# A change to a kernel

A Trainium2 kernel in Tile for eight cores. Each change is traced through the code before it is run; then its result is given, and at the end why.

## The inputs

From the reference program:

~~~python
kernel_name = 'mk_flamingo_gated_d1_seqx_r4_a2100c'
~~~

The reference program's inputs, by name, type and shape, before any split over the cores:

~~~text
x: bfloat16 [32, 128, 512]
ctx_512: bfloat16 [32, 128, 128]
g_xattn: bfloat16 [1]
g_ffn: bfloat16 [1]
L0_ffn_Wr: bfloat16 [512, 7]
L0_ffn_br: bfloat16 [7]
L0_ffn_gate_bias: bfloat16 [7]
L0_ffn_Wup: bfloat16 [7, 512, 512]
L0_ffn_bup: bfloat16 [7, 512]
L0_ffn_Wgate: bfloat16 [7, 512, 512]
L0_ffn_bgate: bfloat16 [7, 512]
L0_ffn_Wdown: bfloat16 [7, 512, 512]
L0_ffn_bdown: bfloat16 [7, 512]
L0_ffn_Wsu: bfloat16 [512, 512]
L0_ffn_bsu: bfloat16 [512]
L0_ffn_Wsg: bfloat16 [512, 512]
L0_ffn_bsg: bfloat16 [512]
L0_ffn_Wsd: bfloat16 [512, 512]
L0_ffn_bsd: bfloat16 [512]
~~~

## The kernel

This version passes the check below.

~~~python
from contextlib import ExitStack
import concourse.bass as bass
import concourse.tile as tile
from concourse import dve_ops, mybir
from concourse.libnrt import PhysicalAddress, logical_to_physical_core_id
from concourse.replica_groups import get_dma_mask_from_physical
F32 = mybir.dt.float32
BF16 = mybir.dt.bfloat16
I32 = mybir.dt.int32
U32 = mybir.dt.uint32
U16 = mybir.dt.uint16
ACTF = mybir.ActivationFunctionType
ALU = mybir.AluOpType
AX = mybir.AxisListType
NB = 4
E = 7
def input_shard_spec():
    ax = ("core_a", "core_b", "hbm")
    return {"x": (ax, None, None), "ctx_512": (ax, None, None)}
STORES = {
    (0, 0): [(1, 2, 3), (4, 5), (6, 7)],
    (0, 1): [(1, 2, 3), (4, 5), (6, 7)],
    (1, 0): [(1, 2), (3, 4), (5, 6, 7)],
    (1, 1): [(1, 2, 3), (4, 5, 6, 7)],
}
KLIM = 200.0
UW = 258
PE_TAIL = 4
def rsqrt(nc, pool, var, n, tag, res):
    v = pool.tile([128, n], F32, name=f"rs_v{tag}")
    y = pool.tile([128, n], F32, name=f"rs_y{tag}")
    t = pool.tile([128, n], F32, name=f"rs_t{tag}")
    res.append(y)
    nc.vector.tensor_scalar(out=v[:], in0=var, scalar1=1e-5, scalar2=None, op0=ALU.add)
    yield
    nc.vector.tensor_scalar(
        out=y[:].bitcast(I32), in0=v[:].bitcast(I32), scalar1=1, scalar2=None, op0=ALU.logical_shift_right
    )
    yield
    nc.vector.tensor_scalar(
        out=y[:].bitcast(I32), in0=y[:].bitcast(I32), scalar1=-1.0, scalar2=float(0x5F3759DF), op0=ALU.mult, op1=ALU.add
    )
    for _ in range(2):
        yield
        nc.vector.tensor_tensor(out=t[:], in0=y[:], in1=y[:], op=ALU.mult)
        yield
        nc.vector.scalar_tensor_tensor(out=t[:], in0=t[:], scalar=-0.5, in1=v[:], op0=ALU.mult, op1=ALU.mult)
        yield
        nc.vector.scalar_tensor_tensor(out=y[:], in0=t[:], scalar=1.5, in1=y[:], op0=ALU.add, op1=ALU.mult)
    yield
def rsqrt_pool(nc, pool, var, n, tag, mhalf):
    y = pool.tile([128, n], F32, name=f"rp{tag}")
    nc.gpsimd.tensor_scalar(out=y[:], in0=var, scalar1=1e-5, scalar2=None, op0=ALU.add)
    nc.gpsimd.tensor_tensor(out=y[:], in0=y[:], in1=mhalf[:, 0:n], op=ALU.pow)
    return y
def drain(*gens):
    gens = list(gens)
    while gens:
        for g in list(gens):
            if next(g, gens) is gens:
                gens.remove(g)
def kernel(tc: tile.TileContext, ins: dict, outs: list) -> None:
    nc = tc.nc
    x, ctx = ins["x"], ins["ctx_512"]
    out = outs[0]
    with ExitStack() as st:
        const = st.enter_context(tc.tile_pool(name="const", bufs=1))
        wpool = st.enter_context(tc.tile_pool(name="w", bufs=1))
        small = st.enter_context(tc.tile_pool(name="small", bufs=2))
        psp = st.enter_context(tc.tile_pool(name="psp", bufs=1, space=bass.MemoryType.PSUM))
        work = st.enter_context(tc.tile_pool(name="work", bufs=2))
        def pt(shape, dt, name):
            return psp.tile(shape, dt, name=name, tag="pt", bufs=2)
        def pbig(shape, name):
            return psp.tile(shape, F32, name=name, tag="big", bufs=2)
        def pfree(shape, dt, name):
            return psp.tile(shape, dt, name=name, tag="acc0", bufs=1)
        def pacc(name):
            return [psp.tile([128, 512], F32, name=f"{name}_{t}", tag=f"acc{t}", bufs=1) for t in range(2)]
        mhalf = const.tile([128, 2], F32, name="mhalf")
        nc.gpsimd.memset(mhalf[:], -0.5)
        call = const.tile([128, NB, 128], BF16, name="call")
        nc.sync.dma_start(out=call[:], in_=ctx[:, :, :].rearrange("b t d -> t b d"))
        xs = []
        for b in range(NB):
            xt = const.tile([128, 512], BF16, name=f"x{b}")
            (nc.scalar if b % 2 == 0 else nc.sync).dma_start(out=xt[:], in_=x[b])
            xs.append(xt)
        gts = const.tile([128, 2], BF16, name="gts")
        rb = const.tile([128, 2, 8], BF16, name="rb")
        nc.gpsimd.memset(rb[:], -1.0e30)
        wr = const.tile([128, 4, 8], BF16, name="wr")
        bst = const.tile([64, 128], BF16, name="bst")
        bdn = const.tile([128, 512], BF16, name="bdn")
        nc.gpsimd.memset(wr[:], 0.0)
        nc.sync.dma_start(out=gts[:, 0:1], in_=ins["g_xattn"][:].partition_broadcast(128))
        nc.sync.dma_start(out=gts[:, 1:2], in_=ins["g_ffn"][:].partition_broadcast(128))
        nc.sync.dma_start(out=wr[:, :, 0:E], in_=ins["L0_ffn_Wr"][:, :].rearrange("(k p) e -> p k e", p=128))
        nc.sync.dma_start(out=rb[:, 0, 0:E], in_=ins["L0_ffn_br"][:].partition_broadcast(128))
        nc.sync.dma_start(out=rb[:, 1, 0:E], in_=ins["L0_ffn_gate_bias"][:].partition_broadcast(128))
        W = {}
        def load_w(key, ap):
            t = wpool.tile([128, 4, 512], BF16, name=f"w_{key[0]}_{key[1]}")
            nc.sync.dma_start(out=t[:], in_=ap.rearrange("(k p) n -> p k n", p=128))
            W[key] = t
        load_w(("u", 7), ins["L0_ffn_Wsu"][:, :])
        load_w(("g", 7), ins["L0_ffn_Wsg"][:, :])
        load_w(("d", 7), ins["L0_ffn_Wsd"][:, :])
        for e in range(E):
            load_w(("u", e), ins["L0_ffn_Wup"][e])
            load_w(("g", e), ins["L0_ffn_Wgate"][e])
            load_w(("d", e), ins["L0_ffn_Wdown"][e])
        onesb = const.tile([128, 256], BF16, name="onesb")
        nc.vector.memset(onesb[:], 1.0)
        ident = const.tile([128, 128], BF16, name="ident")
        nc.gpsimd.affine_select(
            out=ident[:], in_=onesb[:, 0:128], pattern=[[-1, 128]], compare_op=ALU.is_equal, fill=0.0, base=0,
            channel_multiplier=1)
        xnp, cp, vvs = [], [], []
        for b in range(NB):
            t = const.tile([128, 8, 32], BF16, name=f"cp{b}")
            nc.gpsimd.memset(t[:], 1.0)
            cp.append(t)
            t = const.tile([128, 2, 4, 4, 32], BF16, name=f"xnp{b}")
            nc.vector.memset(t[:], 0.0)
            xnp.append(t)
        tg = const.tile([128, 2], F32, name="tg")
        for b in range(NB):
            vvs.append(const.tile([128, 8, 17], BF16, name=f"vv{b}"))
        for b in range(NB):
            nc.gpsimd.tensor_copy(cp[b][:, :, 0:16], call[:, b, :].rearrange("p (k d) -> p k d", d=16))
        def make_vv(b):
            nc.gpsimd.memset(vvs[b][:], 1.0)
            nc.gpsimd.tensor_scalar(
                out=vvs[b][:, :, 0:16], in0=call[:, b, :].rearrange("p (k d) -> p k d", d=16), scalar1=tg[:, 0:1],
                scalar2=None, op0=ALU.mult)
        ub = const.tile([128, 128], BF16, name="ub")
        bT = const.tile([128, 64], F32, name="bT")
        sel = const.tile([128, E, 128], BF16, name="sel")
        ys = [const.tile([128, 2, 512], BF16, name=f"ys{i}") for i in range(3)]
        idx = [const.tile([128, 2, 2], I32, name=f"idx{g}") for g in range(2)]
        eoff = const.tile([128, 8], F32, name="eoff")
        ggs = [const.tile([128, 4, 256], BF16, name=f"gg{i}") for i in range(3)]
        x1s = [const.tile([128, 2, 512], F32, name=f"x1_{g}") for g in range(2)]
        xns = [const.tile([128, 2, 512], BF16, name=f"xn_{g}") for g in range(2)]
        xTs = [const.tile([128, 4, 256], BF16, name=f"xT{g}") for g in range(2)]
        posm = [const.tile([128, 2, 8], F32, name=f"posm{g}") for g in range(2)]
        wpb = [const.tile([128, 2, 128], BF16, name=f"wpb{g}") for g in range(2)]
        wpT = [const.tile([128, 2, 128], BF16, name=f"wpT{g}") for g in range(2)]
        cnts = [const.tile([128, 8, 2], I32, name=f"cnt{g}") for g in range(2)]
        dummy = const.tile([128, 1], F32, name="dummy")
        iota8 = const.tile([128, 8], I32, name="iota8")
        iota256 = const.tile([128, 256], BF16, name="iota256")
        slot = const.tile([128, 2], F32, name="slot")
        def pool_constants():
            nc.gpsimd.memset(bdn[:], 0.0)
            nc.gpsimd.dma_start(out=bst[0:28, :], in_=ins["L0_ffn_bup"][:, :].rearrange("e (k p) -> (e k) p", p=128))
            nc.gpsimd.dma_start(out=bst[28:32, :], in_=ins["L0_ffn_bsu"][:].rearrange("(k p) -> k p", p=128))
            nc.gpsimd.dma_start(out=bst[32:60, :], in_=ins["L0_ffn_bgate"][:, :].rearrange("e (k p) -> (e k) p", p=128))
            nc.gpsimd.dma_start(out=bst[60:64, :], in_=ins["L0_ffn_bsg"][:].rearrange("(k p) -> k p", p=128))
            nc.gpsimd.dma_start(out=bdn[0:7, :], in_=ins["L0_ffn_bdown"][:, :])
            nc.gpsimd.dma_start(out=bdn[7:8, :], in_=ins["L0_ffn_bsd"][:].rearrange("(o h) -> o h", o=1))
            for t, pat, cm in ((iota8, [[1, 8]], 0), (iota256, [[1, 256]], 0), (slot, [[128, 2]], 1)):
                nc.gpsimd.iota(t[:], pattern=pat, base=0, channel_multiplier=cm, allow_small_or_imprecise_dtypes=True)
            nc.gpsimd.affine_select(
                out=ub[:], in_=onesb[:, 0:128], pattern=[[1, 128]], compare_op=ALU.is_gt, fill=0.0, base=0,
                channel_multiplier=-1)
            nc.gpsimd.affine_select(
                out=ub[:], in_=ub[:], pattern=[[1, 128]], compare_op=ALU.not_equal, fill=-1024.0, base=0,
                channel_multiplier=-1)
        rb2 = const.tile([128, 8], F32, name="rb2")
        def middle_constants():
            nc.gpsimd.tensor_tensor(out=rb2[:], in0=rb[:, 0, :], in1=rb[:, 1, :], op=ALU.add)
            for g in range(2):
                nc.gpsimd.memset(wpb[g][:], 0.0)
                nc.gpsimd.memset(wpb[g][:, :, 7:8], 1.0)
            nc.gpsimd.memset(ggs[0][:], 0.0)
        def late_constants():
            for t in ggs[1:]:
                nc.gpsimd.memset(t[:], 0.0)
            nc.gpsimd.iota(eoff[:], pattern=[[256, 8]], base=0, channel_multiplier=0, allow_small_or_imprecise_dtypes=True)
            for t in ys:
                nc.gpsimd.memset(t[:], 0.0)
            nc.gpsimd.memset(sel[:], 1.0)
            nc.gpsimd.affine_select(
                out=sel[:], in_=sel[:], pattern=[[-1, E], [0, 128]], compare_op=ALU.is_equal, fill=0.0, base=-8,
                channel_multiplier=1)
            for g in range(2):
                nc.gpsimd.dma_start(
                    out=yrows[g][7 * 256 : 7 * 256 + 1, :], in_=ys[0][0:1, 0:1, :].rearrange("p a b -> p (a b)"))
        yrows = [nc.dram_tensor(f"yrows{g}", [7 * 256 + 1, 512], BF16) for g in range(2)]
        mvs = {}
        rs = {}
        def bn(b, pool, tag=""):
            bs = small.tile([128, 6], F32, name="bs", bufs=4)
            nc.vector.bn_stats(bs[:], xs[b][:])
            return bs
        def aggr(b, bs, mv):
            nc.vector.bn_aggr(mv[:, b % mv.shape[1], :], bs[:])
        def ln1(b, dst, mv, r, ss=(0, 1)):
            k = b % mv.shape[1]
            j = k % r.shape[1]
            for s in ss:
                nc.vector.tensor_scalar(
                    out=dst[:, s, :, :, 0:16].rearrange("p g k d -> p k g d"),
                    in0=xs[b][:, s * 256 : s * 256 + 256].rearrange("p (k g d) -> p k g d", g=4, d=16),
                    scalar1=mv[:, k, 0:1], scalar2=r[:, j : j + 1], op0=ALU.subtract, op1=ALU.mult,
                )
        kTs = [const.tile([128, 8, 128], BF16, name=f"kT{b}") for b in range(3)]
        qTs = [const.tile([128, 2, 4, 128], BF16, name=f"qT{b}") for b in range(2)]
        kTs, qTs = kTs + kTs[0:1], qTs * 2
        nc.vector.memset(kTs[0][:], 0.0)
        nc.gpsimd.memset(kTs[1][:], 0.0)
        def k_pe(b):
            pk = pt([128, 2, 128], BF16, "pk")
            for s in range(2):
                nc.tensor.transpose(pk[:, s, :], cp[b][:, s * 4 : s * 4 + 4, :].rearrange("p k d -> p (k d)"), ident[:])
            return pk
        def k_out(eng, dst, pk):
            for j in range(4):
                r = slice(32 * j, 32 * j + 32)
                eng(dst[r].rearrange("p (s j) t -> p s j t", j=4)[:, :, j, :], pk[r])
        def q_pe(b, xq):
            pq = pt([128, 2, 4, 128], BF16, "pq")
            for s in range(2):
                for g in range(4):
                    nc.tensor.transpose(pq[:, s, g, :], xq[:, s, g].rearrange("p k d -> p (k d)"), ident[:])
            return pq
        def slow_maxima():
            scratch = work.tile([128, 3, 1024], BF16, name="scratch", tag="P")
            nc.vector.memset(scratch[:], 0.0)
            xq = scratch[:, 0, :].rearrange("p (s g k d) -> p s g k d", s=2, g=4, k=4)
            kx = scratch[:, 1, :].rearrange("p (k t) -> p k t", k=8)
            qx = scratch[:, 2, :].rearrange("p (s g t) -> p s g t", s=2, g=4)
            mv = small.tile([128, NB, 2], F32, name="mvs")
            for b in range(NB):
                aggr(b, bn(b, small), mv)
            r = []
            drain(rsqrt(nc, small, mv[:, :, 1], NB, "s", r))
            for b in range(NB):
                ln1(b, xq, mv, r[0])
                pk = k_pe(b)
                k_out(nc.vector.tensor_copy, kx, pk)
                pq = q_pe(b, xq)
                nc.vector.tensor_copy(qx, pq[:])
                for s in range(2):
                    mneg = small.tile([128, 4, 4], F32, name="mneg")
                    for j in range(4):
                        ps = pt([128, 4, 128], F32, "ps")
                        for g in range(4):
                            nc.tensor.matmul(
                                ps[:, g, :], lhsT=qx[:, s, g, :], rhs=kx[:, s * 4 + j, :], start=True, stop=True)
                        nc.vector.tensor_reduce(out=mneg[:, :, j], in_=ps[:], axis=AX.X, op=ALU.max)
                    nc.vector.tensor_scalar(
                        out=xnp[b][:, s, :, :, 16], in0=mneg[:], scalar1=-1.0, scalar2=None, op0=ALU.mult)
        Ps = [None] * NB
        def score(b, q):
            s, jp = q // 2, q % 2
            if q == 0:
                Ps[b] = work.tile([128, 8, 512], BF16, name="P", tag="P")
            sc = pbig([128, 2, 512], "sc")
            for jj in range(2):
                j = jp * 2 + jj
                nc.tensor.matmul(
                    sc[:, jj, :], lhsT=kTs[b][:, s * 4 + j, :],
                    rhs=qTs[b][:, s].rearrange("p g t -> p (g t)"), start=True, stop=True,
                )
            k0 = s * 4 + jp * 2
            nc.scalar.activation(Ps[b][:, k0 : k0 + 2, :], sc[:], ACTF.Exp, scale=0.25)
        pos_ = {}
        pa = pacc("po")
        def keep_clock(n):
            for i in range(n):
                nc.tensor.matmul(
                    pa[i % 2][:, 272:512], lhsT=onesb[:, 0:128], rhs=onesb[:, 0:240], start=True, stop=True)
        def values(b, ks=range(8)):
            pos_[b] = po = [t[:, 0:272].rearrange("p (h d) -> p h d", d=17) for t in pa]
            for k in ks:
                for g in range(4):
                    nc.tensor.matmul(
                        po[k // 4][:, (k % 4) * 4 + g, :], lhsT=Ps[b][:, k, g * 128 : (g + 1) * 128],
                        rhs=vvs[b][:, k, :], start=True, stop=True,
                    )
        aos = {}
        def g_norm(b):
            po = pos_[b]
            rec = small.tile([128, 2, 16], F32, name="rec")
            for f in range(2):
                nc.vector.reciprocal(rec[:, f], po[f][:, :, 16])
            yield
            aos[b] = ao = work.tile([128, 512], F32, name="ao", tag="ao")
            for f in range(2):
                nc.vector.tensor_tensor(
                    out=ao[:, f * 256 : f * 256 + 256].rearrange("p (h d) -> p h d", d=16),
                    in0=po[f][:, :, 0:16], in1=rec[:, f].unsqueeze(2).to_broadcast([128, 16, 16]), op=ALU.mult)
            yield
        def x1_add(b, eng):
            eng.tensor_tensor(out=x1s[b // 2][:, b % 2, :], in0=aos[b][:], in1=xs[b][:], op=ALU.add)
        def ln2_stats(b):
            g, t = b // 2, b % 2
            x1 = x1s[g][:, t, :]
            mv2 = small.tile([128, 2], F32, name="mv2")
            bs2 = small.tile([128, 6], F32, name="bs2")
            nc.vector.bn_stats(bs2[:], x1)
            nc.vector.bn_aggr(mv2[:], bs2[:])
            return mv2, rsqrt_pool(nc, small, mv2[:, 1:2], 1, "b", mhalf)
        def ln2_apply(b, mv2, r):
            g, t = b // 2, b % 2
            nc.vector.tensor_scalar(
                out=xns[g][:, t, :], in0=x1s[g][:, t, :], scalar1=mv2[:, 0:1], scalar2=r[:], op0=ALU.subtract,
                op1=ALU.mult)
        def g_ln2_pair(g, lag):
            mv2 = small.tile([128, 2, 2], F32, name="mv2p")
            for t in range(2):
                nc.vector.tensor_tensor(
                    out=x1s[g][:, t, :], in0=aos[2 * g + t][:], in1=xs[2 * g + t][:], op=ALU.add)
                yield
            bs2 = [small.tile([128, 6], F32, name="bs2") for _ in range(2)]
            for t in range(2):
                nc.vector.bn_stats(bs2[t][:], x1s[g][:, t, :])
                yield
            for t in range(2):
                nc.vector.bn_aggr(mv2[:, t, :], bs2[t][:])
            yield
            r = rsqrt_pool(nc, small, mv2[:, :, 1], 2, "p", mhalf)
            yield "pause" if lag else None
            for t in range(2):
                nc.vector.tensor_scalar(
                    out=xns[g][:, t, :], in0=x1s[g][:, t, :], scalar1=mv2[:, t, 0:1], scalar2=r[:, t : t + 1],
                    op0=ALU.subtract, op1=ALU.mult)
                yield
        def g_ln2_t2(g):
            yield "pause"
            px = pfree([128, 2, 4, 128], BF16, "px2")
            for t in range(2):
                for k in range(4):
                    nc.tensor.transpose(px[:, t, k, :], xns[g][:, t, k * 128 : (k + 1) * 128], ident[:])
            yield "pause"
            nc.vector.tensor_copy(
                xTs[g][:].rearrange("p k (t c) -> p k t c", t=2), px[:].rearrange("p t k c -> p k t c"))
            yield "pause"
        def g_ln2_t(b, lag=0):
            g, t = b // 2, b % 2
            xT, xn2 = xTs[g], xns[g][:, t, :]
            px = pt([128, 4, 128], BF16, "px")
            for k in range(4):
                nc.tensor.transpose(px[:, k, :], xn2[:, k * 128 : (k + 1) * 128], ident[:])
            yield "pause" if lag else None
            nc.vector.tensor_copy(xT[:, :, t * 128 : (t + 1) * 128], px[:])
            yield "pause" if lag else None
        def g_router(g, lag=0):
            xT = xTs[g]
            pp_tile = pfree if lag else pt
            pg = pp_tile([128, 2, 8], F32, "pg")
            for t in range(2):
                for k in range(4):
                    nc.tensor.matmul(
                        pg[:, t, :], lhsT=xT[:, k, t * 128 : (t + 1) * 128], rhs=wr[:, k, :],
                        start=(k == 0), stop=(k == 3),
                    )
            yield "pause" if lag else None
            gate = small.tile([128, 2, 8], F32, name="gate")
            bg = small.tile([128, 2, 8], F32, name="bg")
            nc.vector.tensor_tensor(
                out=gate[:], in0=pg[:], in1=rb[:, 0:1, :].to_broadcast([128, 2, 8]), op=ALU.add)
            nc.vector.tensor_tensor(
                out=bg[:], in0=pg[:], in1=rb2[:].unsqueeze(1).to_broadcast([128, 2, 8]), op=ALU.add)
            yield
            mx = small.tile([128, 2, 8], F32, name="mx")
            mi = small.tile([128, 2, 8], U32, name="mi")
            for t in range(2):
                nc.vector.max(out=mx[:, t, :], in_=bg[:, t, :])
            yield
            for t in range(2):
                nc.vector.max_index(out=mi[:, t, :], in_max=mx[:, t, :], in_values=bg[:, t, :])
            yield
            oh = small.tile([128, 2, 2, 8], F32, name="oh")
            nc.vector.tensor_tensor(
                out=oh[:], in0=iota8[:].unsqueeze(1).unsqueeze(1).to_broadcast([128, 2, 2, 8]),
                in1=mi[:, :, 0:2].bitcast(I32).unsqueeze(3).to_broadcast([128, 2, 2, 8]), op=ALU.is_equal,
            )
            yield
            M = small.tile([128, 2, 8], BF16, name="M")
            nc.vector.tensor_tensor(out=M[:], in0=oh[:, :, 0, :], in1=oh[:, :, 1, :], op=ALU.add)
            Mh = small.tile([128, 2, 8], F32, name="Mh")
            yield
            nc.vector.tensor_scalar(out=Mh[:], in0=M[:], scalar1=0.5, scalar2=None, op0=ALU.mult)
            if lag:
                yield "pause"
            pp = pp_tile([128, 3, 8], F32, "pp")
            nc.tensor.matmul(pp[:, 0, :], lhsT=ub[:], rhs=M[:, 0, :], start=True, stop=True)
            nc.tensor.matmul(pp[:, 1, :], lhsT=ub[:], rhs=M[:, 1, :], start=True, stop=False)
            nc.tensor.matmul(pp[:, 1, :], lhsT=onesb[:, 0:128], rhs=M[:, 0, :], start=False, stop=True)
            nc.tensor.matmul(pp[:, 2, :], lhsT=onesb[:, 0:128], rhs=M[:, 0, :], start=True, stop=False)
            nc.tensor.matmul(pp[:, 2, :], lhsT=onesb[:, 0:128], rhs=M[:, 1, :], start=False, stop=True)
            yield
            mg = small.tile([128, 2, 8], F32, name="mg")
            nc.vector.tensor_tensor(out=mg[:], in0=Mh[:], in1=gate[:], op=ALU.mult)
            yield
            gs = small.tile([128, 2], F32, name="gs")
            nc.vector.tensor_reduce(out=gs[:], in_=mg[:], axis=AX.X, op=ALU.add)
            yield "pause" if lag else None
            nc.vector.tensor_scalar(out=posm[g][:], in0=pp[:, 0:2, :], scalar1=1024.0, scalar2=None, op0=ALU.add)
            z = small.tile([128, 2, 8], F32, name="z")
            nc.vector.tensor_tensor(
                out=z[:], in0=gate[:], in1=gs[:].unsqueeze(2).to_broadcast([128, 2, 8]), op=ALU.subtract)
            if lag:
                yield "pause"
            nc.scalar.activation(z[:], z[:], ACTF.Tanh)
            yield
            nc.vector.tensor_scalar(
                out=wpb[g][:, :, 8:16], in0=pp[:, 0:2, :], scalar1=1024.0, scalar2=None, op0=ALU.add)
            nc.vector.tensor_scalar(out=cnts[g][:, :, 0], in0=pp[:, 2, :], scalar1=1.0, scalar2=None, op0=ALU.max)
            bigc = small.tile([128, 8], F32, name="bigc")
            nc.vector.tensor_scalar(
                out=bigc[:], in0=pp[:, 2, :], scalar1=128.5, scalar2=511.0, op0=ALU.is_gt, op1=ALU.mult)
            yield "pause" if lag else None
            nc.vector.tensor_scalar(out=cnts[g][:, :, 1], in0=bigc[:], scalar1=1.0, scalar2=None, op0=ALU.add)
            yield
            nc.vector.scalar_tensor_tensor(
                out=wpb[g][:, :, 0:7], in0=z[:, :, 0:7], scalar=1.0, in1=Mh[:, :, 0:7], op0=ALU.add, op1=ALU.mult)
            yield "pause" if lag else None
            pw = pp_tile([128, 2, 128], BF16, "pw")
            for t in range(2):
                nc.tensor.transpose(pw[:, t, :], wpb[g][:, t, :], ident[:])
            yield "pause" if lag else None
            nc.vector.tensor_copy(wpT[g][:], pw[:])
            yield
            row = small.tile([128, 2, 8], F32, name="row")
            nc.vector.tensor_tensor(
                out=row[:], in0=posm[g][:], in1=eoff[:].unsqueeze(1).to_broadcast([128, 2, 8]), op=ALU.add)
            yield
            if g:
                nc.vector.memset(row[:, :, E - PE_TAIL : E], 7.0 * 256)
            yield
            rows2 = small.tile([128, 2, 2, 8], F32, name="rows2")
            nc.vector.tensor_tensor(
                out=rows2[:], in0=oh[:], in1=row[:].unsqueeze(2).to_broadcast([128, 2, 2, 8]), op=ALU.mult)
            yield
            rowf = small.tile([128, 2, 2], F32, name="rowf")
            nc.vector.tensor_reduce(out=rowf[:], in_=rows2[:], axis=AX.X, op=ALU.add)
            yield
            nc.vector.tensor_copy(idx[g][:], rowf[:])
            yield
        regs = {}
        def load_regs(i, g, e):
            why = "a count of 256 tokens, at least 1, and one of two constants"
            for eng, nm in ((nc.tensor, "pe"), (nc.scalar, "act"), (nc.vector, "dve")):
                _, (n, n2) = nc.values_load_multi_w_load_instructions(
                    cnts[g][0:1, e, :], engines=[eng.engine], min_val=1, max_val=512,
                    skip_runtime_bounds_check_because=why)
                r = [eng.shape_register((i % 8) * 4 + k) for k in range(3)]
                if nm == "dve":
                    eng.move_shape(r, [[(1, n), (256, 4)], [(1, n), (UW, 4)], [(0, n), (1, 4)]])
                    regs["dve4", g, e], regs["dveu", g, e], regs["dveb", g, e] = r
                else:
                    eng.move_shape(r[0:2], [[(1, n)], [(1, n2)]])
                    regs[nm, g, e], regs[nm + "2", g, e] = r[0:2]
        def dyn(ap, key, g, e):
            return ap if e == 7 else ap.shape_from_register(regs[key, g, e])
        state = {}
        background = []
        def bg(n=1):
            for _ in range(n):
                r = next(background[0], background) if background else "pause"
                if r is background:
                    background.pop(0)
                elif r == "pause":
                    return
        def on_tensor(g, e):
            return g == 1 and e >= E - PE_TAIL
        def stage_s(i, g, e):
            while g and background:
                bg()
            s = state[i] = {}
            if e == 7:
                return
            s["S"] = S = work.tile([128, 2, 256], BF16, name="S", bufs=3)
            for t in range(2):
                nc.vector.tensor_scalar(
                    out=S[:, t, :], in0=iota256[:], scalar1=posm[g][:, t, e : e + 1], scalar2=None, op0=ALU.is_equal)
        def stage_d(i, g, e):
            s = state[i]
            if e == 7:
                s["x"] = xTs[g]
                return
            load_regs(i, g, e)
            S = s["S"]
            pr = small.tile([128, 2], F32, name="pr", bufs=6)
            px = pbig([128, 4, 256], "pxg")
            for m in range(4):
                for t in range(2):
                    nc.tensor.matmul(
                        dyn(px[:, m, :], "pe", g, e), lhsT=xns[g][:, t, m * 128 : (m + 1) * 128],
                        rhs=dyn(S[:, t, :], "pe", g, e), start=(t == 0), stop=(t == 1))
            on_pe = on_tensor(g, e)
            ps = pt([128, 512], F32, "pst")
            if on_pe:
                nc.tensor.matmul(
                    ps[:, 0:256], lhsT=sel[:, e, :], rhs=wpT[g][:].rearrange("p t c -> p (t c)"), start=True, stop=True)
            for c in range(2):
                for t in range(2):
                    nc.tensor.matmul(
                        ps[:, 256 + c : 257 + c], lhsT=S[:, t, c * 128 : (c + 1) * 128], rhs=wpb[g][:, t, e : e + 1],
                        start=(t == 0), stop=(t == 1))
            xg = work.tile([128, 4, 256], BF16, name="xg", bufs=3)
            nc.vector.tensor_copy(dyn(xg[:], "dve4", g, e), dyn(px[:], "dve4", g, e))
            nc.vector.tensor_copy(pr[:], ps[:, 256:258])
            bg(8)
            if on_pe:
                ST = work.tile([128, 2, 256], BF16, name="ST", bufs=PE_TAIL)
                for c in range(2):
                    nc.vector.tensor_scalar(
                        out=ST[:, c, :], in0=ps[:, 0:256], scalar1=slot[:, c : c + 1], scalar2=None, op0=ALU.is_equal)
                    bg()
                s["ST"] = ST
            s["x"], s["pr"] = xg, pr
        def ffn_up(p, g, e, kind, src, ms=range(4)):
            for m in ms:
                for k in range(4):
                    nc.tensor.matmul(
                        dyn(p[:, m, :], "pe", g, e), lhsT=W[kind, e][:, k, m * 128 : (m + 1) * 128],
                        rhs=dyn(src[:, k, :], "pe", g, e), start=(k == 0), stop=(k == 3))
        def u_out(i, g, e, p):
            u, b4 = state[i]["u"], bT[:, e * 4 : e * 4 + 4]
            if e == 7:
                nc.vector.tensor_tensor(
                    out=u, in0=p[:], in1=b4.unsqueeze(2).to_broadcast([128, 4, 256]), op=ALU.add)
            else:
                nc.vector.custom_op(
                    dve_ops.TENSOR_TENSOR_REDUCE_ADD_ADD, out=dyn(u, "dveu", g, e), in0=dyn(p[:], "dve4", g, e),
                    in1=dyn(b4.unsqueeze(2).to_broadcast([128, 4, 256]), "dveb", g, e), s0=0.0, s1=1.0)
            bg(8)
        def stage_u(i, g, e):
            s = state[i]
            p = pbig([128, 4, 256], "pu")
            s["u"] = work.tile([128, 4, UW], BF16, name="u", bufs=3)[:, :, 0:256]
            ffn_up(p, g, e, "u", s["x"])
            u_out(i, g, e, p)
        def stage_g(i, g, e):
            s = state[i]
            p = pbig([128, 4, 256], "pg")
            ffn_up(p, g, e, "g", s["u"])
            sg = work.tile([128, 4, 256], BF16, name="sg")
            for m in range(4):
                nc.scalar.activation(
                    dyn(sg[:, m, :], "act", g, e), dyn(p[:, m, :], "act", g, e), ACTF.Silu,
                    bias=bT[:, 32 + e * 4 + m : 33 + e * 4 + m])
            s["sg"] = sg
        def stage_m(i, g, e):
            s = state[i]
            sg = s["sg"]
            s["gg"] = gg = ggs[i % 3]
            if e == 7:
                nc.vector.tensor_tensor(out=gg[:], in0=sg[:], in1=s["u"], op=ALU.mult)
            else:
                nc.vector.custom_op(
                    dve_ops.TENSOR_TENSOR_REDUCE, out=dyn(gg[:], "dve4", g, e), in0=dyn(sg[:], "dve4", g, e),
                    in1=dyn(s["u"], "dveu", g, e), s0=0.0, s1=1.0)
        def first(g):
            if g in accs:
                return False
            accs[g] = pacc(f"acc{g}")
            return True
        accs = {}
        def stage_dn(i, g, e):
            s = state[i]
            gg = s["gg"]
            if e == 7:
                st0 = first(g)
                for t in range(2):
                    for k in range(4):
                        nc.tensor.matmul(
                            accs[g][t][:], lhsT=gg[:, k, t * 128 : (t + 1) * 128], rhs=W["d", 7][:, k, :],
                            start=st0 and k == 0, stop=False)
                    nc.tensor.matmul(accs[g][t][:], lhsT=wpT[g][:, t, :], rhs=bdn[:], start=False, stop=(g == 0))
                return
            y = ys[i % 3]
            for c in (1, 0):
                py = pt([128, 512], F32, "py")
                for k in range(4):
                    o, w = py[:], W["d", e][:, k, :]
                    if c:
                        o, w = o.shape_from_register(regs["pe2", g, e]), w.shape_from_register(regs["pe2", g, e])
                    nc.tensor.matmul(
                        o, lhsT=gg[:, k, c * 128 : (c + 1) * 128], rhs=w, start=(k == 0), stop=(k == 3))
                if c == 0:
                    nc.scalar.mul(y[:, 0, :], py[:], s["pr"][:, 0:1])
                else:
                    r = regs["act2", g, e]
                    nc.scalar.activation(
                        y[:, 1, :].shape_from_register(r), py[:].shape_from_register(r), ACTF.Identity, scale=s["pr"][:, 1:2])
            s["y"] = y
            if not on_tensor(g, e):
                nc.gpsimd.dma_start(
                    out=yrows[g][e * 256 : e * 256 + 256, :].rearrange("(c p) h -> p c h", p=128), in_=y[:])
        def fetch(g, t):
            yab = work.tile([128, 2, 512], BF16, name="yab", tag="ao")
            ya = [yab[:, k, :] for k in range(2)]
            for k in range(2):
                nc.gpsimd.indirect_dma_start(
                    out=ya[k], out_offset=None, in_=yrows[g][:, :],
                    in_offset=bass.IndirectOffsetOnAxis(ap=idx[g][:, t, k : k + 1], axis=0))
            return ya
        def add_fetched(g, t, ya, cc):
            x1 = x1s[g][:, t, :]
            if g == 0:
                finish_tile(g, t, cc, ya[0])
            else:
                for k in range(2 - t):
                    nc.vector.scalar_tensor_tensor(
                        out=x1, in0=ya[k], scalar=tg[:, 1:2], in1=x1, op0=ALU.mult, op1=ALU.add)
        def stage_c(i, g, e, last, cc):
            s = state[i]
            if e == 7 or not on_tensor(g, e):
                return
            st0 = first(g)
            for t in range(2):
                for c in range(2):
                    o, w = accs[g][t][:], s["y"][:, c, :]
                    if c:
                        o, w = o.shape_from_register(regs["pe2", g, e]), w.shape_from_register(regs["pe2", g, e])
                    nc.tensor.matmul(
                        o, lhsT=s["ST"][:, c, t * 128 : (t + 1) * 128], rhs=w, start=st0 and c == 0,
                        stop=last and c == 1)
            for t in range(2 if last else 0):
                finish_tile(g, t, cc, accs[g][t][:])
        def add_shared(g):
            for t in range(2):
                x1 = x1s[g][:, t, :]
                nc.vector.scalar_tensor_tensor(
                    out=x1, in0=accs[g][t][:], scalar=tg[:, 1:2], in1=x1, op0=ALU.mult, op1=ALU.add)
        every = nc.dram_tensor("every", [2, 2, 7, 128, 512], BF16)
        o4 = out[:, :, :].rearrange("(r g b) t h -> g b r t h", g=2, b=2)
        ET = mybir.EngineType
        def finish_tile(g, t, cc, moe):
            res = work.tile([128, 512], BF16, name="res")
            nc.vector.scalar_tensor_tensor(
                out=res[:], in0=moe, scalar=tg[:, 1:2], in1=x1s[g][:, t, :], op0=ALU.mult, op1=ALU.add)
            ev = every[g, t]
            parts = STORES[g, t]
            first_sem = sum(len(STORES[k]) for k in sorted(STORES) if k < (g, t))
            for arm in tc.SwitchCoreId([ET.Pool, ET.SP], n=256):
                rank = arm.logical % 8
                base = arm.logical - rank
                if rank:
                    phys = logical_to_physical_core_id(base, arm.node_id_4)
                    pa_ = PhysicalAddress.from_phys(phys, node_id=arm.node_id_4)
                    mask = get_dma_mask_from_physical(arm.pa.phys, phys)
                    part = next(i for i, p in enumerate(parts) if rank in p)
                    cc.remote_dma(
                        ev[rank - 1], res[:], remote_sem=cc.sems[first_sem + part], pid=pa_.pnc, routing_id=pa_.rid,
                        dma_engine_mask=mask)
                else:
                    if g == 0 and t == 0:
                        cc.wait_entry_barrier(synchronizes=[every[:, :, :, :, :]])
                    nc.sync.dma_start(out=o4[g, t, 0], in_=res[:])
                    for i, p in enumerate(parts):
                        n = 0
                        for r in p:
                            sp = logical_to_physical_core_id(base + r, arm.node_id_4)
                            n += bin(get_dma_mask_from_physical(sp, arm.pa.phys)).count("1")
                        src = ev[p[0] - 1 : p[-1]]
                        cc.wait_inc(cc.sems[first_sem + i], n, acquire=[src])
                        nc.sync.dma_start(out=o4[g, t, p[0] : p[-1] + 1], in_=src)
        jobs = [(0, 7)] + [(0, e) for e in range(E)] + [(1, 0), (1, 7)] + [(1, e) for e in range(1, E)]
        N = len(jobs)
        fetched = {}
        fetch_at = {}
        for g in range(2):
            j = max(k for k in range(N) if jobs[k][0] == g and jobs[k][1] < 7 and not on_tensor(*jobs[k]))
            for t in range(2):
                fetch_at[j + 1] = fetch_at.get(j + 1, []) + [(g, t)]
        def step(i):
            if i + 2 < N:
                stage_s(i + 2, *jobs[i + 2])
            if i < N:
                stage_g(i, *jobs[i])
            if i + 1 < N:
                stage_u(i + 1, *jobs[i + 1])
            if i - 1 < N:
                stage_dn(i - 1, *jobs[i - 1])
            if i < N:
                stage_m(i, *jobs[i])
            if i == N:
                for t in range(2):
                    add_fetched(1, t, fetched[1, t], cc)
            j = i - 2
            if j >= 0:
                g, e = jobs[j]
                stage_c(j, g, e, j + 1 == N or jobs[j + 1][0] != g, cc)
            if i + 2 < N:
                stage_d(i + 2, *jobs[i + 2])
            if i == 1:
                add_shared(0)
            for g, t in fetch_at.get(i, []):
                fetched[g, t] = fetch(g, t)
            for g, t in fetch_at.get(i - 1, []):
                if g == 0 or t:
                    ya = fetched[g, t]
                    nc.gpsimd.tensor_tensor(out=ya[0], in0=ya[0], in1=ya[1], op=ALU.add)
            for g, t in fetch_at.get(i - 2, []):
                if g == 0:
                    add_fetched(g, t, fetched[g, t], cc)
        def attention_phase():
            nc.scalar.activation(dummy[:], onesb[:, 0:1], ACTF.Exp)
            keep_clock(14)
            mvA = const.tile([128, 2, 2], F32, name="mvA")
            mvB = const.tile([128, 2, 2], F32, name="mvB")
            ksq = work.tile([128, NB * 128], F32, name="ksq", tag="P")
            nc.scalar.activation(ksq[:], call[:].rearrange("p b d -> p (b d)"), ACTF.Square)
            nc.scalar.activation(tg[:], gts[:], ACTF.Tanh)
            bs0 = bn(0, small)
            kn = const.tile([128, 32], F32, name="kn")
            nc.vector.tensor_reduce(out=kn[:], in_=ksq[:].rearrange("p (k d) -> p k d", d=16), axis=AX.X, op=ALU.add)
            pk = [k_pe(0), k_pe(1)]
            aggr(0, bs0, mvA)
            r0_ = rsqrt_pool(nc, const, mvA[:, 0:1, 1], 1, "A0", mhalf)
            keep_clock(5)
            kok = const.tile([128, 32], BF16, name="kok")
            nc.vector.tensor_scalar(out=kok[:], in0=kn[:], scalar1=KLIM, scalar2=None, op0=ALU.is_le)
            k_out(nc.scalar.copy, kTs[0], pk[0])
            pf = pa[0][:, 0:32]
            nc.tensor.matmul(pf, lhsT=onesb[:, 0:128], rhs=kok[:], start=True, stop=True)
            k_out(nc.scalar.copy, kTs[1], pk[1])
            bs1 = bn(1, small)
            kmin = const.tile([128, 1], F32, name="kmin")
            nc.vector.tensor_reduce(out=kmin[:], in_=pf, axis=AX.X, op=ALU.min)
            kflag = const.tile([128, 1], I32, name="kflag")
            nc.vector.tensor_scalar(out=kflag[:], in0=kmin[:], scalar1=127.5, scalar2=None, op0=ALU.is_lt)
            aggr(1, bs1, mvA)
            r1_ = rsqrt_pool(nc, const, mvA[:, 1:2, 1], 1, "A1", mhalf)
            flag = nc.values_load(
                kflag[0:1, 0:1], engines=[ET.PE, ET.DVE], min_val=0, max_val=1,
                skip_runtime_bounds_check_because="a comparison writes 0 or 1")
            with tc.If(flag > 0):
                slow_maxima()
            for b in range(NB):
                make_vv(b)
            ln1(0, xnp[0], mvA, r0_)
            pq0 = q_pe(0, xnp[0])
            ln1(1, xnp[1], mvA, r1_, (0,))
            nc.vector.tensor_copy(qTs[0][:, 0], pq0[:, 0])
            score(0, 0)
            score(0, 1)
            nc.vector.tensor_copy(qTs[0][:, 1], pq0[:, 1])
            ln1(1, xnp[1], mvA, r1_, (1,))
            bs2 = bn(2, small)
            score(0, 2)
            pq1 = q_pe(1, xnp[1])
            bs3 = bn(3, small)
            aggr(2, bs2, mvB)
            aggr(3, bs3, mvB)
            rB = rsqrt_pool(nc, const, mvB[:, :, 1], 2, "B", mhalf)
            score(0, 3)
            nc.gpsimd.memset(kTs[2][:], 0.0)
            pool_constants()
            nc.vector.tensor_copy(qTs[1][:], pq1[:])
            pk = [k_pe(2), k_pe(3)]
            ln1(2, xnp[2], mvB, rB)
            ln1(3, xnp[3], mvB, rB)
            score(1, 0)
            k_out(nc.vector.tensor_copy, kTs[2], pk[0])
            pq2 = q_pe(2, xnp[2])
            score(1, 1)
            values(0, range(2))
            k_out(nc.vector.tensor_copy, kTs[3], pk[1])
            nc.vector.tensor_copy(qTs[2][:], pq2[:])
            score(1, 2)
            values(0, range(2, 8))
            score(1, 3)
            drain(g_norm(0))
            pq3 = q_pe(3, xnp[3])
            nc.vector.tensor_copy(qTs[3][:], pq3[:])
            x1_add(0, nc.gpsimd)
            middle_constants()
            score(2, 0)
            values(1)
            score(2, 1)
            drain(g_norm(1))
            l0 = ln2_stats(0)
            x1_add(1, nc.vector)
            l1 = ln2_stats(1)
            late_constants()
            score(2, 2)
            ln2_apply(0, *l0)
            score(2, 3)
            t0 = g_ln2_t(0)
            next(t0)
            drain(t0)
            score(3, 0)
            ln2_apply(1, *l1)
            t1 = g_ln2_t(1)
            next(t1)
            drain(t1)
            score(3, 1)
            values(2)
            score(3, 2)
            drain(g_norm(2))
        with tc.collective(
            replica_groups=[list(range(8))], shared_outs=[every[:, :, :, :, :]], sems=sum(len(p) for p in STORES.values())
        ) as cc:
            with tc.manual_schedule(engines={ET.PE, ET.Activation, ET.DVE, ET.Pool}):
                attention_phase()
                r0 = g_router(0)
                next(r0)
                score(3, 3)
                nc.scalar.activation(dummy[:], onesb[:, 0:1], ACTF.Silu)
                pb = pt([128, 64], BF16, "pb")
                nc.tensor.transpose(pb[:], bst[:], ident[0:64, 0:64])
                def tail_b():
                    yield from g_ln2_pair(1, 2)
                    yield "pause"
                    yield from g_ln2_t2(1)
                    yield from g_router(1, 2)
                for _ in range(5):
                    next(r0)
                j0 = jobs[0]
                stage_s(0, *j0)
                stage_d(0, *j0)
                p0 = pbig([128, 4, 256], "pu")
                state[0]["u"] = work.tile([128, 4, UW], BF16, name="u", bufs=3)[:, :, 0:256]
                ffn_up(p0, *j0, "u", xTs[0], (0, 1))
                next(r0)
                nc.vector.tensor_copy(bT[:], pb[:])
                next(r0)
                next(r0)
                ffn_up(p0, *j0, "u", xTs[0], (2, 3))
                next(r0)
                stage_s(1, *jobs[1])
                next(r0)
                next(r0)
                values(3)
                u_out(0, *j0, p0)
                next(r0)
                next(r0)
                stage_s(2, *jobs[2])
                stage_d(1, *jobs[1])
                stage_g(0, *j0)
                drain(g_norm(3))
                background.append(r0)
                background.append(tail_b())
                stage_u(1, *jobs[1])
                stage_m(0, *j0)
                stage_d(2, *jobs[2])
                for i in range(1, N + 2):
                    step(i)
~~~

## The check

Each version is built for the chip and then run in the instruction-level simulator with its race detector on. The run must end, and the outputs must be finite and agree with the reference within bounds. A version can fail by a data race, a semaphore race, a deadlock, NaN or inf, wrong values, a read of memory that it has not written, or a refusal by the build. The simulator fills memory that was never written with NaN and refuses most reads of bytes that still belong to an earlier tile. Tile gives a tile its slot at its first write; tiles of one tag take their slots in the order in which the code first writes them, while other ready work may be reordered; a deadlock over slots is found when the kernel is built.

## Change 1, to the kernel above

~~~diff
--- before.py
+++ after.py
@@ -269,10 +269,10 @@
             nc.scalar.activation(Ps[b][:, k0 : k0 + 2, :], sc[:], ACTF.Exp, scale=0.25)
         pos_ = {}
         pa = pacc("po")
-        def keep_clock(n):
+        def keep_clock(n, tiles=(0, 1)):
             for i in range(n):
                 nc.tensor.matmul(
-                    pa[i % 2][:, 272:512], lhsT=onesb[:, 0:128], rhs=onesb[:, 0:240], start=True, stop=True)
+                    pa[tiles[i % len(tiles)]][:, 272:512], lhsT=onesb[:, 0:128], rhs=onesb[:, 0:240], start=True, stop=True)
         def values(b, ks=range(8)):
             pos_[b] = po = [t[:, 0:272].rearrange("p (h d) -> p h d", d=17) for t in pa]
             for k in ks:
@@ -479,20 +479,25 @@
             for t in range(2):
                 nc.vector.tensor_scalar(
                     out=S[:, t, :], in0=iota256[:], scalar1=posm[g][:, t, e : e + 1], scalar2=None, op0=ALU.is_equal)
+        def stage_dx(i, g, e):
+            s = state[i]
+            load_regs(i, g, e)
+            S = s["S"]
+            px = s["px"] = pbig([128, 4, 256], "pxg")
+            for m in range(4):
+                for t in range(2):
+                    nc.tensor.matmul(
+                        dyn(px[:, m, :], "pe", g, e), lhsT=xns[g][:, t, m * 128 : (m + 1) * 128],
+                        rhs=dyn(S[:, t, :], "pe", g, e), start=(t == 0), stop=(t == 1))
         def stage_d(i, g, e):
             s = state[i]
             if e == 7:
                 s["x"] = xTs[g]
                 return
-            load_regs(i, g, e)
-            S = s["S"]
+            if "px" not in s:
+                stage_dx(i, g, e)
+            S, px = s["S"], s["px"]
             pr = small.tile([128, 2], F32, name="pr", bufs=6)
-            px = pbig([128, 4, 256], "pxg")
-            for m in range(4):
-                for t in range(2):
-                    nc.tensor.matmul(
-                        dyn(px[:, m, :], "pe", g, e), lhsT=xns[g][:, t, m * 128 : (m + 1) * 128],
-                        rhs=dyn(S[:, t, :], "pe", g, e), start=(t == 0), stop=(t == 1))
             on_pe = on_tensor(g, e)
             ps = pt([128, 512], F32, "pst")
             if on_pe:
@@ -515,6 +520,37 @@
                     bg()
                 s["ST"] = ST
             s["x"], s["pr"] = xg, pr
+        def first_up(ms, p):
+            for m in ms:
+                for k in range(4):
+                    nc.tensor.matmul(
+                        p[:, m, :], lhsT=W["u", 7][:, k, m * 128 : (m + 1) * 128], rhs=xTs[0][:, k, :],
+                        start=(k == 0), stop=(k == 3))
+        def first_u_out(p):
+            us = [const.tile([128, 2, 256], BF16, name=f"u_first{h}") for h in range(2)]
+            state[0]["us"] = us
+            nc.vector.tensor_tensor(
+                out=us[0][:], in0=p[:, 0:2, :], in1=bT[:, 28:30].unsqueeze(2).to_broadcast([128, 2, 256]), op=ALU.add)
+            for m in (2, 3):
+                nc.scalar.activation(us[1][:, m - 2, :], p[:, m, :], ACTF.Identity, bias=bT[:, 28 + m : 29 + m])
+        def first_gate():
+            s = state[0]
+            ps = [pbig([128, 4, 256], "pg")[:, 0:2, :], pt([128, 2, 256], F32, "pg1")]
+            s["sg"] = sg = work.tile([128, 4, 256], BF16, name="sg")
+            for m in range(4):
+                for k in range(4):
+                    nc.tensor.matmul(
+                        ps[m // 2][:, m % 2, :], lhsT=W["g", 7][:, k, m * 128 : (m + 1) * 128],
+                        rhs=s["us"][k // 2][:, k % 2, :], start=(k == 0), stop=(k == 3))
+            for m in range(4):
+                nc.scalar.activation(
+                    sg[:, m, :], ps[m // 2][:, m % 2, :], ACTF.Silu, bias=bT[:, 60 + m : 61 + m])
+        def first_m():
+            s = state[0]
+            s["gg"] = gg = ggs[0]
+            for h in range(2):
+                nc.vector.tensor_tensor(
+                    out=gg[:, 2 * h : 2 * h + 2, :], in0=s["sg"][:, 2 * h : 2 * h + 2, :], in1=s["us"][h][:], op=ALU.mult)
         def ffn_up(p, g, e, kind, src, ms=range(4)):
             for m in ms:
                 for k in range(4):
@@ -733,12 +769,14 @@
             flag = nc.values_load(
                 kflag[0:1, 0:1], engines=[ET.PE, ET.DVE], min_val=0, max_val=1,
                 skip_runtime_bounds_check_because="a comparison writes 0 or 1")
+            nc.vector.memset(kTs[2][:], 0.0)
             with tc.If(flag > 0):
                 slow_maxima()
-            for b in range(NB):
+            for b in range(3):
                 make_vv(b)
             ln1(0, xnp[0], mvA, r0_)
             pq0 = q_pe(0, xnp[0])
+            keep_clock(4, (1,))
             ln1(1, xnp[1], mvA, r1_, (0,))
             nc.vector.tensor_copy(qTs[0][:, 0], pq0[:, 0])
             score(0, 0)
@@ -752,27 +790,27 @@
             aggr(2, bs2, mvB)
             aggr(3, bs3, mvB)
             rB = rsqrt_pool(nc, const, mvB[:, :, 1], 2, "B", mhalf)
+            make_vv(3)
             score(0, 3)
-            nc.gpsimd.memset(kTs[2][:], 0.0)
             pool_constants()
             nc.vector.tensor_copy(qTs[1][:], pq1[:])
             pk = [k_pe(2), k_pe(3)]
             ln1(2, xnp[2], mvB, rB)
-            ln1(3, xnp[3], mvB, rB)
             score(1, 0)
             k_out(nc.vector.tensor_copy, kTs[2], pk[0])
+            score(1, 1)
             pq2 = q_pe(2, xnp[2])
-            score(1, 1)
-            values(0, range(2))
+            ln1(3, xnp[3], mvB, rB)
+            values(0, range(4))
             k_out(nc.vector.tensor_copy, kTs[3], pk[1])
             nc.vector.tensor_copy(qTs[2][:], pq2[:])
             score(1, 2)
-            values(0, range(2, 8))
+            values(0, range(4, 8))
             score(1, 3)
             drain(g_norm(0))
             pq3 = q_pe(3, xnp[3])
+            x1_add(0, nc.gpsimd)
             nc.vector.tensor_copy(qTs[3][:], pq3[:])
-            x1_add(0, nc.gpsimd)
             middle_constants()
             score(2, 0)
             values(1)
@@ -785,17 +823,17 @@
             score(2, 2)
             ln2_apply(0, *l0)
             score(2, 3)
+            score(3, 0)
+            score(3, 1)
             t0 = g_ln2_t(0)
             next(t0)
             drain(t0)
-            score(3, 0)
+            values(2)
+            score(3, 2)
             ln2_apply(1, *l1)
             t1 = g_ln2_t(1)
             next(t1)
             drain(t1)
-            score(3, 1)
-            values(2)
-            score(3, 2)
             drain(g_norm(2))
         with tc.collective(
             replica_groups=[list(range(8))], shared_outs=[every[:, :, :, :, :]], sems=sum(len(p) for p in STORES.values())
@@ -815,33 +853,32 @@
                     yield from g_router(1, 2)
                 for _ in range(5):
                     next(r0)
-                j0 = jobs[0]
-                stage_s(0, *j0)
-                stage_d(0, *j0)
+                stage_s(0, *jobs[0])
                 p0 = pbig([128, 4, 256], "pu")
-                state[0]["u"] = work.tile([128, 4, UW], BF16, name="u", bufs=3)[:, :, 0:256]
-                ffn_up(p0, *j0, "u", xTs[0], (0, 1))
+                first_up((0, 1), p0)
                 next(r0)
                 nc.vector.tensor_copy(bT[:], pb[:])
                 next(r0)
                 next(r0)
-                ffn_up(p0, *j0, "u", xTs[0], (2, 3))
+                first_up((2, 3), p0)
                 next(r0)
                 stage_s(1, *jobs[1])
                 next(r0)
                 next(r0)
+                stage_dx(1, *jobs[1])
+                first_u_out(p0)
                 values(3)
-                u_out(0, *j0, p0)
                 next(r0)
                 next(r0)
                 stage_s(2, *jobs[2])
                 stage_d(1, *jobs[1])
-                stage_g(0, *j0)
+                next(r0)
+                first_gate()
                 drain(g_norm(3))
                 background.append(r0)
                 background.append(tail_b())
                 stage_u(1, *jobs[1])
-                stage_m(0, *j0)
+                first_m()
                 stage_d(2, *jobs[2])
                 for i in range(1, N + 2):
                     step(i)
~~~

### Trace

1. Hunks in order.
- `keep_clock` gains `tiles`, choosing between `pa[0]` and `pa[1]`, columns 272:512.
- `stage_d` is split; `stage_dx` holds `load_regs` and the gather matmuls into a "big" tile.
- `first_up`, `first_u_out`, `first_gate` and `first_m` are new. They use W 7, `bT`, "big", one "pt" tile, "sg", `ggs[0]` and two const tiles `u_first0/1`.
- The `kTs[2]` memset moves from Pool to DVE, before the `If`. `make_vv(3)` moves later, and four `keep_clock` matmuls are added.
- `ln1(3)`, `score(1,1)`, `values(0)`, `x1_add(0)`, `score(3,0..2)`, `values(2)` and the ln2 transposes are reordered.
- The opening of the expert phase is rewritten around job 0 = (0,7).

2. Added `keep_clock(4, (1,))`: all four matmuls write `pa[1][:, 272:512]`. Does this disturb `pf = pa[0][:, 0:32]`, still read by `kmin`? No: that is the acc0 tile, in another bank. Later `values` writes `pa[1]` columns 0:272, each with `start=True, stop=True`, so cleared written-bits never matter to a sum. Columns 272:512 have no reader.

3. `kTs[2]`: the zeros come from `nc.vector.memset(kTs[2][:], 0.0)`, and the rows are filled by `k_out(nc.vector.tensor_copy, kTs[2], pk[0])`. Both are on DVE, with Tile's dependency between them. The first reader is `score(2,0)`. The slow branch uses `scratch` and not `kTs[2]`. For `vvs[3]`, the sole reader is `values(3)`, long after `make_vv(3)`.

4. Aliased buffers. `kTs[3]` is `kTs[0]`: its `k_out` follows all four `score(0,*)`. `qTs[2]` is `qTs[0]`, copied after `score(0,3)`; `qTs[3]` is `qTs[1]`, copied after `score(1,3)`. `ln1(3)` still precedes `q_pe(3)`. `values(0, range(4))` needs k 0..3, given by `score(0,0)` and `score(0,1)`; the second half needs the other two, also earlier.

5. Tag "P", two slots: ksq, (scratch), P0, P1, P2, P3. Can `score(3,0)` before `values(2)` deadlock? P3 needs the slot of P1, whose reader `values(1)` stands after `score(2,0)` on PE, ahead of `score(3,0)`. P2 remains in its own slot until `values(2)`. The cycle does not form. "ao": aos[2] is written in `g_norm(2)`, after `x1_add(0)`; aos[3] comes after `x1_add(1)`.

6. "pt" in attention, outside the slow branch: pk0, pk1, pq0, pq1, pk2, pk3, pq2, pq3, px, px. pq2 needs pk2 freed: DVE performs `k_out(kTs[2])` after `ln1(2)`, waiting on nothing behind pq2. pq3 needs pk3 freed, and `k_out(kTs[3])` comes before `g_norm(0)` on DVE. The two px tiles follow the `qTs[2]` and `qTs[3]` copies.

7. Router steps, counting yields with lag 0: pg is 1, gate/bg 2, M 6, pp 7, gs 9, posm/Tanh 10, wpb/cnts[...,0] 11, cnts[...,1] 12, wpb weights 13, pw 14, wpT 15, idx 20. The rewritten code has taken 10 when `stage_s(1)` reads `posm[0]`, and 12 when `stage_dx(1)` runs `load_regs`. Does moving the register load up read an unwritten count? No: both columns are written by step 12. Weights (13) precede the `ps` matmuls of `stage_d(1)`.

8. Background count. With the extra `next(r0)`, step 15 has run, leaving 16..20. `bg(8)` in `stage_u(1)` takes five steps, the end, and two steps of `tail_b`; before it took six, the end and one. `bg(8)` in `stage_d(2)` then stops at the same "pause" after `rsqrt_pool` in both versions. The acc0 order of `pfree` and `pacc` is therefore unchanged.

9. "big", two slots: sc(3,3), p0, px(1), first-gate pg, pu(1), pxg(2). px takes the freed sc slot. pg needs p0 read out, done by `first_u_out`, whose DVE and ACT reads wait only on earlier PE work. pu(1) needs px freed by the xg copy in `stage_d(1)`, ahead of it. "pt": pg, pb, pp, pw, pst, pg1. pw follows the bT copy from pb, pst follows pp's readers (steps 10 and 11), and pg1 needs pw or pst freed. The pr copy, pst's last reader, stands in `stage_d(1)`, ahead of `first_gate()`, so pg1 gets its slot; the line before `first_gate()` is `next(r0)`, issuing the wpT copy, which frees pw as well.

10. First-job arithmetic. p0 is [128,4,256] F32, 4 KiB, so m 0,1 lie in one bank and m 2,3 in the next. DVE reads `p[:, 0:2, :]`, ACT the others: different banks. This matters because the Trainium skill's PSUM page states that two engines on one bank and quadrant collide even when both only read. Bias columns: bsu sits in bst rows 28:32, matching `bT[:, 28:30]` and `28 + m`; bsg sits in 60:64, matching `60 + m`. The copy from pb to bT precedes both.

11. `first_gate`: m 0,1 use the first bank of the big tile, m 2,3 one pt bank of 2×256×4 = 2048 bytes. Each m group finishes k = 3 before the next start clears bits, and data survives a clear. k = 0,1 read `us[0]`, k = 2,3 `us[1]`, both fully written. `first_m` fills all of `ggs[0]`, read by `stage_dn(0)`. Operands are legal: DVE and ACT write SBUF, with at most one PSUM input each.

12. Names lost: `state[0]["x"]` and `["u"]` are no longer set. `step` starts at 1, so only `stage_dn(0)` (reads "gg") and `stage_c(0)` (returns for e 7) touch state 0. The "u" slots now begin with job 1, written and read only for n columns. For later jobs `if "px" not in s` runs `stage_dx` once.

13. SBUF bytes per partition. Weights take 24×4096 = 98304. Work: P 16384, ao 4096, S 3072, xg 6144, ST 4096, u 3×2064 = 6192, sg 4096, res 2048, total 46128. The const tiles, small ones at raw size, come to about 63,000, and small to about 2,500. The old total is about 209,900; two tiles of 1024 bytes give about 211,900. The limit, 224 KiB less 16 KiB, is about 208 KiB, by the Trainium skill's SBUF page. Does per-tile rounding close the gap? Rounding every tiny tile to 32 bytes adds about 1,050 and lands within some tens of bytes of the limit, on either side given the approximate figure 208 KiB. The allocator's exact rounding is not in the printed code, so this remains an open risk and not a finding.

14. Forecast: no ordering, slot or value fault is found. The riskiest new access is the pg1 write into "pt" in `first_gate`, closed by the preceding pr copy in `stage_d(1)`, pst's last reader. The two const tiles make a refusal for space the main alternative. The version is expected to pass.

Verdict before the run: it passes the check (chance of passing: 76 in 100).

### Result

The version was refused by the build.

~~~text
ValueError: Not enough space for pool "work" with 45.09375 kb per partition, max_allocated=0 in MemoryType.SB. There was 44.90625 kb per partition left
Pool allocated at kernel.py:91
~~~

## Trying a fix

Step 13 named this risk. Pool "work" needs 45.09375 KiB and 44.90625 remain, so 192 bytes are missing. `u_first0` and `u_first1` add 2048 bytes to `const`. The "u" tag's three slots stand free at job 0; one of them can hold both halves without adding space.

~~~diff
--- before.py
+++ after.py
@@ -528,5 +528,6 @@
                         start=(k == 0), stop=(k == 3))
         def first_u_out(p):
-            us = [const.tile([128, 2, 256], BF16, name=f"u_first{h}") for h in range(2)]
+            u = work.tile([128, 4, UW], BF16, name="u", bufs=3)
+            us = [u[:, 2 * h : 2 * h + 2, 0:256] for h in range(2)]
             state[0]["us"] = us
             nc.vector.tensor_tensor(
~~~

Removing 2048 bytes covers the missing 192 and restores the SBUF total of the passing kernel. The DVE and ACT halves stay disjoint in one "u" slot. That slot is next needed by job 3, whose write follows `first_m` on DVE and the gate matmuls, so no slot cycle forms. The remaining risk is a fault in the reordered opening that the space refusal hid; the traced slot and router orders show none. Chance of passing: 88 in 100.

The patched version passed the check.

The run confirms that taking both halves from the "u" tag ends the refusal for space; it brought out no second fault, and the patched version was not run on a chip. The patch cures the fault, since `const` returns to its earlier size and "work" does not grow. It gives up two separate, lasting tiles: both halves now share one slot and its lifetime. A 2048-byte "xg" slot, unused by job 0, would also hold them.

## Why change 1 failed

The rule comes from the message: a pool must fit in the SBUF left per partition. Tile pads each of the three [4, 258] BF16 "u" slots from 2064 to 2080 bytes, which adds 48 bytes to the 46128 of step 13. Before the change, job 0's whole `u` lay in such a slot, and "work" fitted with 2048 − 192 = 1856 bytes to spare.

On a chip. The build refuses this version, so no program exists and nothing reaches a chip.

The trace in hindsight. Step 13 visited the right tiles, then closed on "about 63,000", "about 2,500" and "within some tens of bytes of the limit, on either side", although a sum this near had to be made in bytes. Its work total of 46128 left "u" unpadded. It also wrote 209,900 plus 2048 as "about 211,900", where the unpadded tiles come to 212032, and its "about 1,050" for rounding is 992 once "u" is included.

With padding to 32 bytes the printed tiles come to const 65472, weights 98304, small 3072 and work 46176: 213024. The Trainium skill's SBUF page gives about 208 KiB usable, or about 212,800, so the sum is already about 200 bytes over. The message's shortfall of 192 bytes agrees with that. Step 14 then ranked the refusal as only the alternative.

To carry over. When a change adds tiles or slots to a pool in a nearly full SBUF, add for every tag the padded size of its largest tile times its slots, and compare the sum with the limit to the byte. Here 2048 added bytes met only 1856 spare.
